# A change to a kernel

A Trainium2 kernel in Tile for eight cores. Each change is traced through the code before it is run; then its result is given, and at the end why.

## The reference

~~~python
import numpy as np
import jax
import jax.numpy as jnp
def _softmax(x, axis=-1):
    return jax.nn.softmax(x, axis=axis)
def _gelu(x):
    return jax.nn.gelu(x, approximate=True)
def _silu(x):
    return jax.nn.silu(x)
def _sigmoid(x):
    return jax.nn.sigmoid(x)
def _layernorm(x, axis=-1, eps=1e-05):
    m = jnp.mean(x, axis=axis, keepdims=True)
    v = jnp.var(x, axis=axis, keepdims=True)
    return (x - m) / jnp.sqrt(v + eps)
def _scatter_add(tgt, idx, src, axis=0):
    return tgt.at[idx].add(src)
def _segment_sum(src, seg, n):
    return jax.ops.segment_sum(src, seg, n)
kernel_name = 'mk_recurrent_d1_jaxref_r4_062429'
def setup_float32(seed: int=0):
    np.random.seed(seed)
    _w = jnp.asarray
    def _L0_attn_setup():
        import jax, jax.numpy as jnp
        import numpy as np
        DIM = 256
        NUM_HEADS = 16
        DIM_HEAD = DIM // NUM_HEADS
        NORM = DIM_HEAD ** (-0.5)
        key = jax.random.key(0)
        k0, k1, k2, k3 = jax.random.split(key, 4)
        B, N = (2, 512)
        x = jax.random.normal(k0, (B, N, DIM), dtype=jnp.float32)
        Wq = jax.random.normal(k1, (NUM_HEADS, DIM_HEAD, DIM_HEAD), dtype=jnp.float32) * DIM_HEAD ** (-0.5)
        Wp = jax.random.normal(k2, (DIM, DIM), dtype=jnp.float32) * DIM ** (-0.5)
        bp = jax.random.normal(k3, (DIM,), dtype=jnp.float32) * 0.01
        return {'x': x, 'Wq': Wq, 'Wp': Wp, 'bp': bp}
    _L0_attn_in = _L0_attn_setup()
    def _L0_ffn_setup():
        import jax, jax.numpy as jnp
        import numpy as np
        import math
        BETA = 0.9
        THRESHOLD = 1.0
        NUM_STEPS = 5
        ALPHA = 2.0
        @jax.custom_vjp
        def spike_fn(u):
            return (u > 0).astype(u.dtype)
        def _spike_fwd(u):
            return (spike_fn(u), u)
        def _spike_bwd(u, g):
            s = jnp.pi / 2.0 * ALPHA * u
            return (g * (ALPHA / 2.0) / (1.0 + s * s),)
        spike_fn.defvjp(_spike_fwd, _spike_bwd)
        key = jax.random.key(0)
        k1, k2, k3 = jax.random.split(key, 3)
        n_embd = 256
        x = jax.random.normal(k1, (4, 512, n_embd), dtype=jnp.float32)
        W_fc = jax.random.normal(k2, (4 * n_embd, n_embd), dtype=jnp.float32) / math.sqrt(n_embd)
        W_proj = jax.random.normal(k3, (n_embd, 4 * n_embd), dtype=jnp.float32) / math.sqrt(4 * n_embd)
        return {'x': x, 'W_fc': W_fc, 'W_proj': W_proj}
    _L0_ffn_in = _L0_ffn_setup()
    _d = {'L0_attn_x': _L0_attn_in['x'], 'L0_attn_Wq': _L0_attn_in['Wq'], 'L0_attn_Wp': _L0_attn_in['Wp'], 'L0_attn_bp': _L0_attn_in['bp'], 'L0_ffn_W_fc': _L0_ffn_in['W_fc'], 'L0_ffn_W_proj': _L0_ffn_in['W_proj']}
    _x0 = _d['L0_attn_x']
    _d['L0_attn_x'] = jax.random.normal(jax.random.fold_in(jax.random.key(0), 1), (16, 1024, 256), dtype=_x0.dtype)
    del _x0
    return _d
def reference_float32(L0_attn_x, L0_attn_Wq, L0_attn_Wp, L0_attn_bp, L0_ffn_W_fc, L0_ffn_W_proj):
    def _L0_attn_ref(x, Wq, Wp, bp):
        import jax, jax.numpy as jnp
        import numpy as np
        DIM = 256
        NUM_HEADS = 16
        DIM_HEAD = DIM // NUM_HEADS
        NORM = DIM_HEAD ** (-0.5)
        B, N, D = x.shape
        xh = x.reshape(B, N, NUM_HEADS, DIM_HEAD)
        q = jnp.einsum('bnhd,hed->bnhe', xh, Wq)
        scores = jnp.einsum('bnhe,bmhe->bhnm', q, q)
        scores = scores / NORM
        attn = jax.nn.softmax(scores, axis=-1)
        res = jnp.einsum('bhnm,bmhe->bnhe', attn, q)
        y = res.reshape(B, N, D)
        y = y @ Wp.T + bp
        return y
    def _L0_ffn_ref(x, W_fc, W_proj):
        import jax, jax.numpy as jnp
        import numpy as np
        import math
        BETA = 0.9
        THRESHOLD = 1.0
        NUM_STEPS = 5
        ALPHA = 2.0
        @jax.custom_vjp
        def spike_fn(u):
            return (u > 0).astype(u.dtype)
        def _spike_fwd(u):
            return (spike_fn(u), u)
        def _spike_bwd(u, g):
            s = jnp.pi / 2.0 * ALPHA * u
            return (g * (ALPHA / 2.0) / (1.0 + s * s),)
        spike_fn.defvjp(_spike_fwd, _spike_bwd)
        h = jnp.square(jax.nn.relu(jnp.einsum('bsd,fd->bsf', x, W_fc)))
        y = jnp.einsum('bsf,df->bsd', h, W_proj)
        def step(mem, _):
            reset = jax.lax.stop_gradient(spike_fn(mem - THRESHOLD))
            mem_new = BETA * mem + y - reset * THRESHOLD
            spk = spike_fn(mem_new - THRESHOLD)
            return (mem_new, spk)
        mem0 = jnp.zeros_like(y)
        _, spks = jax.lax.scan(step, mem0, None, length=NUM_STEPS)
        return jnp.sum(spks, axis=0) / NUM_STEPS
    x = L0_attn_x
    xn = _layernorm(x, axis=-1)
    s = _L0_attn_ref(xn, L0_attn_Wq, L0_attn_Wp, L0_attn_bp)
    g = _silu(_L0_ffn_ref(xn, L0_ffn_W_fc, L0_ffn_W_proj))
    x = x + s * g
    return x
_drawn_inputs = setup_float32
def setup_float32(seed=0):
    import zlib
    import numpy as np
    out = dict(_drawn_inputs(seed))
    spreads = {}
    factors = {'L0_attn_bp': 8.0}
    for name, (base, spread) in spreads.items():
        noise = np.random.default_rng([zlib.crc32(name.encode()), seed]).standard_normal(out[name].shape)
        drawn = base * np.exp(spread * noise) if base else spread * noise
        out[name] = jnp.asarray(drawn.astype(out[name].dtype))
    for name, factor in factors.items():
        out[name] = (out[name] * factor).astype(out[name].dtype)
    return out
def setup_inputs():
    return {k: jnp.asarray(v).astype(jnp.bfloat16) for k, v in setup_float32(0).items()}
def reference(**inputs):
    out = reference_float32(**{k: v.astype(jnp.float32) for k, v in inputs.items()})
    return jax.tree.map(lambda v: v.astype(jnp.bfloat16), out)
~~~

## The kernel

This version passes the check below.

~~~python
import concourse.bass as bass
from concourse import mybir
from concourse.masks import make_identity
A = mybir.ActivationFunctionType
O = mybir.AluOpType
BF = mybir.dt.bfloat16
F32 = mybir.dt.float32
I32 = mybir.dt.int32
AX = mybir.AxisListType
LIMIT = 129.0
CHUNKS = [(0, 0, 512), (0, 512, 512), (1, 0, 512), (1, 512, 256), (1, 768, 128), (1, 896, 128)]
def input_shard_spec():
    return {"L0_attn_x": (("core_a", "core_b", "hbm"), None, None)}
def kernel(tc, ins, outs):
    nc = tc.nc
    x, wq, wp, bp = ins["L0_attn_x"], ins["L0_attn_Wq"], ins["L0_attn_Wp"], ins["L0_attn_bp"]
    wfc, wpj = ins["L0_ffn_W_fc"], ins["L0_ffn_W_proj"]
    out = outs[0]
    PS = bass.MemoryType.PSUM
    with (
        nc.allow_low_precision(reason="bf16 operands of matmuls"),
        tc.tile_pool(name="one", bufs=1) as one,
        tc.tile_pool(name="work", bufs=2) as work,
        tc.tile_pool(name="big", bufs=1) as big,
        tc.tile_pool(name="rp", bufs=3) as rp,
        tc.tile_pool(name="ep", bufs=8) as ep,
        tc.tile_pool(name="ps_s", bufs=2, space=PS) as ps_s,
        tc.tile_pool(name="ps_o", bufs=1, space=PS) as ps_o,
        tc.tile_pool(name="ps_m", bufs=1, space=PS) as ps_m,
    ):
        xs = one.tile([128, 2, 8, 256], BF, name="xs")
        xv = [x[b, :, :].rearrange("(p j) d -> p j d", j=8) for b in range(2)]
        wq_s = one.tile([128, 2, 16], BF, name="wq_s")
        nc.sync.dma_start(out=xs[:, 0, 0:4, :], in_=xv[0][:, 0:4, :])
        nc.scalar.dma_start(out=wq_s[:], in_=wq[:, :, :].rearrange("(a h) e d -> (h e) a d", a=2))
        nc.sync.dma_start(out=xs[:, 0, 4:8, :], in_=xv[0][:, 4:8, :])
        wfc_s = one.tile([128, 8, 256], BF, name="wfc_s")
        wpj_s = one.tile([128, 2, 1024], BF, name="wpj_s")
        wp_s = one.tile([128, 2, 256], BF, name="wp_s")
        bp_s = one.tile([128, 256], BF, name="bp_s")
        def late_loads():
            for t in (xs[:, 1, 0, 0:1], wfc_s[:, 0, 0:1], wpj_s[:, 0, 0:1], wp_s[:, 0, 0:1]):
                nc.gpsimd.tensor_copy(out=t, in_=qt[:, 0, 0, 0:1])
            nc.sync.dma_start(out=xs[:, 1], in_=xv[1])
            nc.sync.dma_start(out=wfc_s[:], in_=wfc[:, :].rearrange("(c p) d -> p c d", p=128))
            nc.sync.dma_start(out=wpj_s[:], in_=wpj[:, :].rearrange("(c p) f -> p c f", p=128))
            nc.sync.dma_start(out=wp_s[:], in_=wp[:, :].rearrange("(c p) d -> p c d", p=128))
            nc.gpsimd.memset(bp_s[:], 0.0)
            nc.sync.dma_start(out=bp_s[0:1, :], in_=bp[:].unsqueeze(0))
        nc.scalar.preload_act_table(A.Sqrt)
        eps = one.tile([128, 1], F32, name="eps")
        nc.gpsimd.memset(eps[:], 1e-5)
        ident = one.tile([128, 128], BF, name="ident")
        make_identity(nc, ident[:])
        bmask = one.tile([128, 8, 16], BF, name="bmask")
        nc.gpsimd.memset(bmask[:], 1.0)
        nc.gpsimd.affine_select(out=bmask[:], in_=bmask[:], compare_op=O.is_ge, fill=0.0,
                                base=0, pattern=[[-16, 8], [0, 16]], channel_multiplier=1)
        nc.gpsimd.affine_select(out=bmask[:], in_=bmask[:], compare_op=O.is_ge, fill=0.0,
                                base=15, pattern=[[16, 8], [0, 16]], channel_multiplier=-1)
        wblk = one.tile([128, 4, 4, 32], BF, name="wblk")
        nc.gpsimd.memset(wblk[:], 0.0)
        sel = one.tile([128, 128], BF, name="sel")
        nc.gpsimd.memset(sel[:], 0.0)
        bias_k = one.tile([128, 1], F32, name="bias_k")
        rowmask = one.tile([128, 1], F32, name="rowmask")
        nc.gpsimd.memset(rowmask[:], 0.0)
        for j in range(4):
            nc.gpsimd.memset(sel[32 * j:32 * j + 32, 32 * j + 16:32 * j + 17], -1.0)
            nc.gpsimd.memset(bias_k[32 * j:32 * j + 32, :], 1.0)
            nc.gpsimd.memset(bias_k[32 * j:32 * j + 16, :], 0.0)
            nc.gpsimd.memset(rowmask[32 * j:32 * j + 16, :], 1.0)
        ones1 = one.tile([128, 128], BF, name="ones1")
        va = one.tile([128, 2, 8, 16, 32], BF, name="va")
        def va_pad(b):
            nc.gpsimd.memset(va[:, b, :, :, 16:32].bitcast(F32), 0.0)
            nc.gpsimd.memset(va[:, b, :, :, 16:17], 1.0)
        def late_constants():
            nc.gpsimd.memset(ones1[:], 0.0)
            nc.gpsimd.memset(ones1[0:1, :], 1.0)
            nc.gpsimd.memset(cneg[:].bitcast(F32), 0.0)
            va_pad(1)
        def soon():
            return tc.high_priority(300)
        def misc(shape, dt):
            return ps_m.tile(shape, dt, name="m", tag="m")
        wexp = one.tile([128, 2, 8, 16], BF, name="wexp")
        wv = one.tile([128, 2, 128], BF, name="wv")
        def build_wq():
            pw = misc([128, 2, 128], BF)
            for a in range(2):
                nc.gpsimd.tensor_tensor(out=wexp[:, a], in0=wq_s[:, a, :].unsqueeze(1).broadcast_to([128, 8, 16]), in1=bmask[:], op=O.mult)
                nc.tensor.transpose(pw[:, a, :], wexp[:, a].rearrange("p h d -> p (h d)"), ident[:])
            nc.scalar.copy(out=wv[:], in_=pw[:])
            for a in range(2):
                nc.gpsimd.tensor_copy(out=wblk[:, 2 * a:2 * a + 2, :, 0:16],
                                      in_=wv[:, a, :].rearrange("p (g h e) -> p g h e", g=2, h=4))
        xnt = one.tile([128, 2, 2, 1024], BF, name="xnt")
        def ln_stats(b, st, js=range(8)):
            if js[0] == 0:
                st["stats"] = work.tile([128, 8, 6], F32, name="stats")
                st["mv"] = work.tile([128, 8, 2], F32, name="mv")
            for j in js:
                nc.vector.bn_stats(out=st["stats"][:, j, :], in_=xs[:, b, j, :])
            for j in js:
                nc.vector.bn_aggr(out=st["mv"][:, j, :], in_=st["stats"][:, j, :])
        def ln_rstd(b, st):
            mv = st["mv"]
            v = work.tile([128, 8], F32, name="v")
            y = work.tile([128, 8], F32, name="rstd")
            nv = work.tile([128, 8], F32, name="nv")
            nmr = work.tile([128, 8], F32, name="nmr")
            ii = work.tile([128, 8], I32, name="ii")
            tt = work.tile([128, 8], F32, name="tt")
            nc.vector.tensor_scalar(out=v[:], in0=mv[:, :, 1], scalar1=1e-5, scalar2=None, op0=O.add)
            nc.vector.tensor_scalar(out=ii[:], in0=v[:].bitcast(I32), scalar1=1, scalar2=None, op0=O.logical_shift_right)
            nc.vector.tensor_scalar(out=y[:].bitcast(I32), in0=ii[:], scalar1=-1.0, scalar2=float(0x5F3759DF), op0=O.mult, op1=O.add)
            nc.vector.tensor_scalar(out=nv[:], in0=v[:], scalar1=-0.5, scalar2=None, op0=O.mult)
            for _ in range(3):
                nc.vector.tensor_tensor(out=tt[:], in0=y[:], in1=y[:], op=O.mult)
                nc.vector.tensor_tensor(out=tt[:], in0=tt[:], in1=nv[:], op=O.mult)
                nc.vector.scalar_tensor_tensor(out=y[:], in0=tt[:], scalar=1.5, in1=y[:], op0=O.add, op1=O.mult)
            nc.vector.scalar_tensor_tensor(out=nmr[:], in0=mv[:, :, 0], scalar=-1.0, in1=y[:], op0=O.mult, op1=O.mult)
            st["rstd"], st["nmr"] = y, nmr
            st["xn"] = big.tile([128, 8, 256], BF, name="xn")
        def ln_rstd_act(st, js):
            if js[0] == 0:
                for n in ("std", "rstd", "nmr"):
                    st[n] = work.tile([128, 8], F32, name=n)
                st["xn"] = big.tile([128, 8, 256], BF, name="xn")
            sl = slice(js[0], js[-1] + 1)
            nc.scalar.activation(st["std"][:, sl], st["mv"][:, sl, 1], A.Sqrt, bias=eps[:])
            nc.vector.reciprocal(out=st["rstd"][:, sl], in_=st["std"][:, sl])
            nc.vector.scalar_tensor_tensor(out=st["nmr"][:, sl], in0=st["mv"][:, sl, 0], scalar=-1.0, in1=st["rstd"][:, sl], op0=O.mult, op1=O.mult)
        def ln_apply(b, st, js, eng):
            for j in js:
                if eng is nc.scalar:
                    nc.scalar.activation(st["xn"][:, j, :], xs[:, b, j, :], A.Identity, scale=st["rstd"][:, j:j + 1], bias=st["nmr"][:, j:j + 1])
                else:
                    eng.tensor_scalar(out=st["xn"][:, j, :], in0=xs[:, b, j, :], scalar1=st["mv"][:, j, 0:1], scalar2=st["rstd"][:, j:j + 1],
                                      op0=O.subtract, op1=O.mult)
        def ln_transpose(b, st, a, ps, eng, js=range(8)):
            for j in js:
                nc.tensor.transpose(ps[:, j, :], st["xn"][:, j, 128 * a:128 * a + 128], ident[:])
            o, i = xnt[:, b, a, 128 * js[0]:128 * js[-1] + 128], ps[:, js[0]:js[-1] + 1, :].rearrange("p j t -> p (j t)")
            if eng is nc.scalar:
                nc.scalar.copy(out=o, in_=i)
            else:
                nc.vector.tensor_copy(out=o, in_=i)
        kt = one.tile([128, 2, 4, 1024], BF, name="kt")
        qt = one.tile([128, 2, 4, 1024], BF, name="qt")
        def proj_k(b, g, c, eng, ps=None):
            cs = slice(512 * c, 512 * c + 512)
            pk = ps if ps is not None else misc([128, 512], F32)[:]
            nc.tensor.matmul(pk, lhsT=wblk[:, g].rearrange("p h e -> p (h e)"), rhs=xnt[:, b, g // 2, cs], start=True, stop=True)
            if eng is nc.scalar:
                nc.scalar.activation(kt[:, b, g, cs], pk, A.Identity, bias=bias_k[:])
            else:
                with soon():
                    nc.vector.tensor_scalar(out=kt[:, b, g, cs], in0=pk, scalar1=bias_k[:], scalar2=None, op0=O.add)
        qmin = one.tile([128, 2, 4, 2], F32, name="qmin")
        sqs = {}
        def square(b, g, c, eng):
            sq = work.tile([128, 512], BF, name="sq")
            cs = slice(512 * c, 512 * c + 512)
            with soon():
                eng.tensor_tensor(out=sq[:], in0=kt[:, b, g, cs], in1=kt[:, b, g, cs], op=O.mult)
            sqs[b, g, c] = sq
        def proj_q(b, g, c, ps=None):
            cs = slice(512 * c, 512 * c + 512)
            pq = ps if ps is not None else misc([128, 512], F32)[:]
            nc.tensor.matmul(pq, lhsT=wblk[:, g].rearrange("p h e -> p (h e)"), rhs=xnt[:, b, g // 2, cs], start=True, stop=False)
            nc.tensor.matmul(pq, lhsT=sel[:], rhs=sqs.pop((b, g, c))[:], start=False, stop=True)
            with soon():
                nc.vector.tensor_scalar(out=qt[:, b, g, cs], in0=pq, scalar1=0.0, scalar2=None, op0=O.add, op1=O.min, accum_out=qmin[:, b, g, c:c + 1])
        flag = one.tile([1, 8], I32, name="flag")
        m128 = one.tile([128, 8], BF, name="m128")
        m1 = one.tile([1, 8], F32, name="m1")
        cmax = one.tile([128, 8, 4, 2], F32, name="cmax")
        cneg = one.tile([128, 8, 128], BF, name="cneg")
        chi = one.tile([128, 8, 4], F32, name="chi")
        checks = []
        def check(b, gs):
            s = len(checks)
            checks.append((b, gs))
            nc.vector.tensor_reduce(out=m128[:, s:s + 1], in_=qmin[:, b, gs[0]:gs[-1] + 1, :], axis=AX.XY, op=O.min)
            pm = misc([1, 128], BF)
            nc.tensor.transpose(pm[:], m128[:, s:s + 1], ident[:])
            with soon():
                nc.vector.tensor_reduce(out=m1[:, s:s + 1], in_=pm[:], axis=AX.X, op=O.min)
            nc.vector.tensor_scalar(out=flag[:, s:s + 1], in0=m1[:, s:s + 1], scalar1=-16.0 - LIMIT, scalar2=None, op0=O.is_lt)
        def true_max(s):
            b, gs = checks[s]
            for g in gs:
                for j in range(8):
                    for h in range(4):
                        for mh in range(2):
                            ps = misc([128, 512], F32)
                            rows = slice(32 * h, 32 * h + 16)
                            nc.tensor.matmul(ps[:], lhsT=qt[rows, b, g, 128 * j:128 * j + 128], rhs=kt[rows, b, g, 512 * mh:512 * mh + 512], start=True, stop=True)
                            nc.vector.tensor_reduce(out=cmax[:, j, h, mh:mh + 1], in_=ps[:], axis=AX.X, op=O.max)
                nc.vector.tensor_reduce(out=chi[:], in_=cmax[:], axis=AX.X, op=O.max)
                cv = cneg[:].rearrange("p j (h e) -> p j h e", e=32)
                nc.vector.tensor_scalar(out=cv[:, :, :, 16], in0=chi[:], scalar1=-1.0, scalar2=None, op0=O.mult)
                nc.vector.scalar_tensor_tensor(out=cv[:, :, :, 17], in0=chi[:], scalar=-1.0, in1=cv[:, :, :, 16], op0=O.mult, op1=O.subtract)
                for j in range(8):
                    pt = misc([128, 128], BF)
                    nc.tensor.transpose(pt[:], cneg[:, j, :], ident[:])
                    qs = qt[:, b, g, 128 * j:128 * j + 128]
                    nc.vector.scalar_tensor_tensor(out=qs, in0=qs, scalar=rowmask[:], in1=pt[:], op0=O.mult, op1=O.add)
        def guard(s):
            fl = flag[0:1, s:s + 1]
            unsafe = nc.values_load(fl, engines=(mybir.EngineType.PE, mybir.EngineType.DVE), min_val=0, max_val=1)
            with tc.If(unsafe, preferred_fallthrough_block=False):
                true_max(s)
        def proj_v(b, a, q, eng, ps=None):
            pv = ps if ps is not None else misc([128, 4, 128], F32)[:]
            for k in range(4):
                j = 4 * q + k
                nc.tensor.matmul(pv[:, k, :], lhsT=xnt[:, b, a, 128 * j:128 * j + 128], rhs=wv[:, a, :], start=True, stop=True)
            o, i = va[:, b, 4 * q:4 * q + 4, 8 * a:8 * a + 8, 0:16], pv.rearrange("p k (h e) -> p k h e", h=8)
            if eng is nc.scalar:
                nc.scalar.copy(out=o, in_=i)
            else:
                with soon():
                    nc.vector.tensor_copy(out=o, in_=i)
        wfct = one.tile([128, 2, 1024], BF, name="wfct")
        wpjt = one.tile([128, 8, 256], BF, name="wpjt")
        wpt = one.tile([128, 2, 256], BF, name="wpt")
        def load_wfc(a):
            pt = misc([128, 8, 128], BF)
            for c in range(8):
                nc.tensor.transpose(pt[:, c, :], wfc_s[:, c, 128 * a:128 * a + 128], ident[:])
            nc.vector.tensor_copy(out=wfct[:, a, :], in_=pt[:].rearrange("p c f -> p (c f)"))
        def load_wpj(a):
            pt = misc([128, 8, 128], BF)
            for c in range(8):
                nc.tensor.transpose(pt[:, c, :], wpj_s[:, a, 128 * c:128 * c + 128], ident[:])
            nc.vector.tensor_copy(out=wpjt[:, :, 128 * a:128 * a + 128], in_=pt[:])
        def load_wp():
            pt = misc([128, 2, 2, 128], BF)
            for a in range(2):
                for c in range(2):
                    nc.tensor.transpose(pt[:, a, c, :], wp_s[:, c, 128 * a:128 * a + 128], ident[:])
            nc.vector.tensor_copy(out=wpt[:], in_=pt[:].rearrange("p a c d -> p a (c d)"))
        gate = one.tile([128, 16, 256], BF, name="gate")
        fst = {}
        def ffn_fc(b, c, f):
            if f == 0:
                fst["h"] = work.tile([128, 8, 512], BF, name="h")
            h = fst["h"]
            ph = misc([128, 512], F32)
            for a in range(2):
                nc.tensor.matmul(ph[:], lhsT=wfct[:, a, 128 * f:128 * f + 128], rhs=xnt[:, b, a, 512 * c:512 * c + 512], start=(a == 0), stop=(a == 1))
            r = rp.tile([128, 512], F32, name="r")
            with soon():
                nc.vector.tensor_scalar(out=r[:], in0=ph[:], scalar1=0.0, scalar2=None, op0=O.max)
            nc.gpsimd.tensor_tensor(out=h[:, f, :], in0=r[:], in1=r[:], op=O.mult)
        def ffn_y(b, c, k, part):
            h = fst["h"]
            if part == 0:
                fst["py"] = misc([128, 2, 256], F32)
            py = fst["py"]
            i = part // 2
            for f in range(4 * (part % 2), 4 * (part % 2) + 4):
                nc.tensor.matmul(py[:, i, :], lhsT=h[:, f, 128 * (2 * k + i):128 * (2 * k + i) + 128], rhs=wpjt[:, f, :], start=(f == 0), stop=(f == 7))
        def ffn_y2(b, c, k):
            py = fst["py"]
            y = work.tile([128, 512], F32, name="y")
            with soon():
                nc.vector.tensor_copy(out=y[:], in_=py[:].rearrange("p a d -> p (a d)"))
            cnt = work.tile([128, 512], BF, name="cnt")
            st = {"y": y, "mem": y, "cnt": cnt}
            vq.append((lif_start, (st,)))
            for _ in range(4):
                for i in range(3):
                    vq.append((lif_step, (st, i)))
            vq.append((lif_gate, (st, b, c, k)))
            blocks.append(st)
        def lif_start(st):
            nc.vector.tensor_scalar(out=st["cnt"][:], in0=st["y"][:], scalar1=1.0, scalar2=None, op0=O.is_gt)
        def lif_step(st, i):
            y, mem, cnt = st["y"], st["mem"], st["cnt"]
            if i == 0:
                st["u"] = work.tile([128, 512], F32, name="u")
                nc.vector.scalar_tensor_tensor(out=st["u"][:], in0=mem[:], scalar=0.9, in1=y[:], op0=O.mult, op1=O.add)
            elif i == 1:
                nxt = work.tile([128, 512], F32, name="mem")
                nc.vector.scalar_tensor_tensor(out=nxt[:], in0=mem[:], scalar=1.0, in1=st["u"][:], op0=O.is_gt, op1=O.subtract, reverse1=True)
                st["mem"] = nxt
            else:
                nc.vector.scalar_tensor_tensor(out=cnt[:], in0=mem[:], scalar=1.0, in1=cnt[:], op0=O.is_gt, op1=O.add)
        def lif_gate(st, b, c, k):
            cnt = st["cnt"]
            th = work.tile([128, 512], BF, name="th")
            nc.scalar.activation(th[:], cnt[:], A.Tanh, scale=0.1)
            t0 = b * 8 + 4 * c + 2 * k
            nc.vector.scalar_tensor_tensor(out=gate[:, t0:t0 + 2, :].rearrange("p a d -> p (a d)"), in0=th[:], scalar=1.0, in1=cnt[:], op0=O.add, op1=O.mult)
            blocks.remove(st)
            gates.add((b, c, k))
        state = {}
        def finish_group(ch, gs):
            w = ch[2]
            po = state.pop("po")
            rn = state["rn"]
            normalise(ch, gs, rn, po)
            if gs[-1] == 3:
                state.pop("rn")
        def normalise(ch, gs, rn, po):
            nt, ng = ch[2] // 128, len(gs)
            pc = po
            if ch != CHUNKS[-1]:
                pc = work.tile([128, nt, 4 * ng, 17], F32, name="pc")
                with soon():
                    nc.vector.tensor_copy(out=pc[:], in_=po[:, :, :, 0:17])
            rc = work.tile([128, nt, 4 * ng], F32, name="rc")
            nc.vector.reciprocal(out=rc[:], in_=pc[:, :, :, 16])
            nc.vector.tensor_tensor(out=rn[:, :, 64 * gs[0]:64 * gs[0] + 64 * ng].rearrange("p n (h e) -> p n h e", e=16), in0=pc[:, :, :, 0:16],
                                    in1=rc[:].unsqueeze(3).broadcast_to([128, nt, 4 * ng, 16]), op=O.mult)
            if gs[-1] == 3:
                ready.append((ch, rn))
        def chunk_ready():
            if not ready:
                return False
            b, t0, w = ready[0][0]
            return all((b, t // 512, (t % 512) // 256) in gates for t in range(t0, t0 + w, 128))
        def chunk_stages(ch, rn):
            b, t0, w = ch
            nt = w // 128
            j0 = t0 // 128
            kk = min(nt, 2)
            st = {}
            out_st = []
            def turn(k):
                if k == 0:
                    st["mine"] = work.tile([128, nt, 256], BF, name="mine")
                pr = misc([128, 2, kk, 128], BF)
                for a in range(2):
                    for n in range(kk):
                        nc.tensor.transpose(pr[:, a, n, :], rn[:, k + n, 128 * a:128 * a + 128], ident[:])
                st["rt"] = rt = work.tile([128, 2, kk * 128], BF, name="rt")
                with soon():
                    nc.vector.tensor_copy(out=rt[:], in_=pr[:].rearrange("p a n t -> p a (n t)"))
            def project(k):
                rt, mine = st["rt"], st["mine"]
                py = ps_s.tile([128, kk, 256], F32, name="py", tag="s") if ch == CHUNKS[-1] else misc([128, kk, 256], F32)
                for n in range(kk):
                    nc.tensor.matmul(py[:, n, :], lhsT=ones1[:], rhs=bp_s[:], start=True, stop=False)
                    for a in range(2):
                        nc.tensor.matmul(py[:, n, :], lhsT=rt[:, a, 128 * n:128 * n + 128], rhs=wpt[:, a, :], start=False, stop=(a == 1))
                sg = work.tile([128, kk, 256], F32, name="sg")
                j = j0 + k
                with soon():
                    nc.vector.scalar_tensor_tensor(out=sg[:], in0=py[:], scalar=0.1, in1=gate[:, b * 8 + j:b * 8 + j + kk, :], op0=O.mult, op1=O.mult)
                nc.vector.tensor_tensor(out=mine[:, k:k + kk, :], in0=sg[:], in1=xs[:, b, j:j + kk, :], op=O.add)
                send(k)
            def send(k):
                mine = st["mine"][:, k:k + kk, :]
                last = ch == CHUNKS[-1]
                every = big.tile([128, 8, kk * 256], BF, name="every", tag="every")
                with tc.collective(replica_groups=[list(range(8))], shared_outs=[every[:]], sems=1) as cc:
                    (recv,) = cc.sems
                    inc = cc.remote_dma_broadcast_einops(every[:], mine.rearrange("p n d -> p (n d)"), remote_sem=recv, repeat="R p f -> S p R f")
                    cc.wait_inc(recv, inc, acquire=[every[:]])
                ov = out[:, :, :].rearrange("(r b) (p j) d -> b p r j d", b=2, j=8)[b]
                for r, eng in ((0, nc.sync), (4, nc.scalar if last else nc.sync)):
                    eng.dma_start(out=ov[:, r:r + 4, j0 + k:j0 + k + kk, :], in_=every[:, r:r + 4, :].rearrange("p r (j d) -> p r j d", d=256))
            for k in range(0, nt, kk):
                out_st += [(turn, (k,)), (project, (k,))]
            return out_st
        units = []
        for ch in CHUNKS:
            nm = 512 // ch[2]
            units += [(ch, g, m, nm, h) for g in range(4) for m in range(0, 8, nm) for h in range(4)]
        tiles, first_tile = [], {}
        while units:
            n = 3
            for u in units[:n]:
                first_tile.setdefault((u[0], u[1]), len(tiles))
            tiles.append(units[:n])
            units = units[n:]
        def scores(i):
            tl = tiles[i]
            st = ps_s.tile([128, 1536], F32, name="st", tag="s")
            with tc.high_priority(400):
                for k in range(max(u[3] for u in tl)):
                    for i, ((b, t0, w), g, m, nm, h) in enumerate(tl):
                        if k < nm:
                            o = 512 * i + w * k
                            nc.tensor.matmul(st[:, o:o + w], lhsT=kt[32 * h:32 * h + 32, b, g, 128 * (m + k):128 * (m + k) + 128],
                                             rhs=qt[32 * h:32 * h + 32, b, g, t0:t0 + w], start=True, stop=True)
            e = ep.tile([128, 1536], BF, name="e")
            n = 512 * len(tl)
            nc.scalar.activation(e[:, :n], st[:, :n], A.Exp, scale=4.0)
            return e
        def pv_matmuls(tl, e):
            for i, (ch, g, m, nm, h) in enumerate(tl):
                b, t0, w = ch
                nt = w // 128
                ng = 4 // nt
                gl = g % ng
                first = m == 0 and h == 0 and gl == 0
                if first:
                    state["po"] = ps_o.tile([128, nt, 4 * ng, 32], F32, name="po", tag="po")
                    if g == 0:
                        state["rn"] = work.tile([128, nt, 256], BF, name="rn")
                po = state["po"]
                for k in range(nm):
                    for n in range(nt):
                        o = 512 * i + w * k + 128 * n
                        nc.tensor.matmul(po[:, n, 4 * gl + h, :], lhsT=e[:, o:o + 128], rhs=va[:, b, m + k, 4 * g + h, :],
                                         start=(first and k == 0 and n == 0), stop=(m + k == 7), skip_group_check=True)
                if m + nm == 8 and h == 3 and gl == ng - 1:
                    finish_group(ch, list(range(g - ng + 1, g + 1)))
        vq, blocks, pq, ready, gates = [], [], [], [], set()
        st0, st1 = {}, {}
        build_wq()
        va_pad(0)
        pt0 = ps_s.tile([128, 8, 128], BF, name="pt0", tag="s")
        ph0 = ps_s.tile([128, 3, 512], F32, name="ph0", tag="s")
        pq1 = ps_o.tile([128, 512], F32, name="pq1", tag="po")
        for c in range(2):
            js = list(range(4 * c, 4 * c + 4))
            ln_stats(0, st0, js)
            ln_rstd_act(st0, js)
            ln_apply(0, st0, js[:3], nc.vector)
            ln_apply(0, st0, js[3:], nc.scalar)
            ln_transpose(0, st0, 0, pt0[:], nc.vector, js)
            proj_k(0, 0, c, nc.scalar, ps=ph0[:, c, :])
            square(0, 0, c, nc.vector)
            proj_q(0, 0, c, ps=ph0[:, 2, :] if c == 0 else pq1[:])
        check(0, [0])
        warm = one.tile([128, 1], F32, name="warm")
        nc.scalar.activation(warm[:], kt[:, 0, 0, 1023:1024], A.Exp, scale=0.0)
        for q in range(2):
            proj_v(0, 0, q, nc.scalar, ps=ph0[:, q, :].rearrange("p (k f) -> p k f", k=4))
        guard(0)
        late_loads()
        late_constants()
        LATE = 10**6
        bg = []
        COST = {proj_k: 1350, proj_v: 1450}
        def put(due, f, *a, cond=None, pre=None, cost=None):
            bg.append((due, cond, pre, f, a, cost or COST.get(f, 1550)))
        c0, c1, c2 = CHUNKS[:3]
        def tile_of(ch, g):
            return first_tile[ch, g]
        def put_kq(b, g, due):
            for c in range(2):
                put(due, proj_k, b, g, c, nc.vector)
            for c in range(2):
                put(due, proj_q, b, g, c, pre=(square, (b, g, c, nc.vector)))
        def put_ffn(b, c, due):
            for f in range(8):
                put(due, ffn_fc, b, c, f)
            for k in range(2):
                for part in range(4):
                    put(due, lambda k=k, part=part: [ffn_y(b, c, k, part), ffn_y2(b, c, k) if part == 3 else None],
                        cond=(lambda: len(blocks) < 2))
        guards = []
        now = {"i": -1, "free": 0}
        def put_check(due, b, gs):
            def f():
                check(b, gs)
                guards.append((min(now["i"] + 3, due), len(checks) - 1))
            put(due - 1, f)
        due = tile_of(c0, 1) - 3
        put_kq(0, 1, due - 1)
        put_check(due, 0, [1])
        due = tile_of(c0, 2) - 3
        put(due - 1, lambda: ln_transpose(0, st0, 1, misc([128, 8, 128], BF)[:], nc.vector))
        put_kq(0, 2, due - 1)
        put_check(due, 0, [2])
        for q in range(2):
            put(due + 1, proj_v, 0, 1, q, nc.vector)
        due = tile_of(c0, 3) - 3
        put_kq(0, 3, due - 1)
        put_check(due, 0, [3])
        for j in range(8):
            vq.append((ln_stats, (1, st1, [j])))
        vq.append((ln_rstd, (1, st1)))
        for js in ([0, 1, 2, 3], [4, 5, 6, 7]):
            vq.append((ln_apply, (1, st1, js, nc.vector)))
        vq.append((lambda: gates.add("ln1"), ()))
        for a in range(2):
            put(LATE, lambda a=a: ln_transpose(1, st1, a, misc([128, 8, 128], BF)[:], nc.vector), cond=lambda: "ln1" in gates)
        for f in (load_wfc, load_wpj):
            for a in range(2):
                put(LATE, f, a)
        put(LATE, load_wp)
        put_ffn(0, 0, LATE)
        due = tile_of(c2, 0) - 3
        for a in range(2):
            for q in range(2):
                put(due - 1, proj_v, 1, a, q, nc.vector)
        for g in range(4):
            put_kq(1, g, due - 1)
            put_check(due, 1, [g])
        put_ffn(0, 1, LATE)
        put_ffn(1, 0, LATE)
        put_ffn(1, 1, LATE)
        def pop_bg():
            f, a, cost = bg.pop(0)[3:]
            f(*a)
            now["free"] = max(now["free"], 1331 * now["i"]) + cost
            if bg and bg[0][2] is not None:
                bg[0][2][0](*bg[0][2][1])
        es = [scores(0), scores(1)]
        for i, tl in enumerate(tiles):
            now["i"] = i
            while guards and guards[0][0] <= i:
                guard(guards.pop(0)[1])
            if i + 2 < len(tiles):
                es.append(scores(i + 2))
            pv_matmuls(tl, es[i])
            if chunk_ready() and not pq:
                pq.extend(chunk_stages(*ready.pop(0)))
            if now["free"] < 1331 * (i + 1):
                if pq:
                    f, a = pq.pop(0)
                    f(*a)
                    now["free"] = max(now["free"], 1331 * i) + 1400
                elif bg and (bg[0][1] is None or bg[0][1]()):
                    pop_bg()
            while any(c[0] <= i + 1 for c in bg):
                pop_bg()
            for _ in range(2 if len(vq) > 14 else 1):
                if vq:
                    f, a = vq.pop(0)
                    f(*a)
        assert not bg and not vq, (len(bg), len(vq))
        while pq or ready:
            if not pq:
                pq.extend(chunk_stages(*ready.pop(0)))
            f, a = pq.pop(0)
            f(*a)
~~~

## The check

Each version is built for the chip and then run in the instruction-level simulator with its race detector on. The run must end, and the outputs must be finite and agree with the reference within bounds. A version can fail by a data race, a semaphore race, a deadlock, NaN or inf, wrong values, a read of memory that it has not written, or a refusal by the build. The simulator fills memory that was never written with NaN and refuses most reads of bytes that still belong to an earlier tile. Tile gives a tile its slot at its first write; tiles of one tag take their slots in the order in which the code first writes them, while other ready work may be reordered; a deadlock over slots is found when the kernel is built. The race detector takes semaphore waits and drains, with what follows from them, as order. Queue order serves between TensorE's matmuls and transposes, except in the row-tile case below; on another engine it does not order a compute instruction's write after an earlier compute instruction's read, whatever the distance. It also counts as data races, when nothing orders them, two engines on one PSUM bank and 32-partition quadrant, reads included; two matmuls from different row tiles of one tiling mode into one bank and quadrant; and two Pool instructions in which different Q7 cores both read or both write the same 16 partitions, the cores being counted from each operand's start partition. A wait on an engine's compute instruction covers its earlier compute instructions. Most reads of SBUF or PSUM bytes last written under another tensor's name are refused, padding included.

## Change 1, to the kernel above

~~~diff
--- before.py
+++ after.py
@@ -7,7 +7,7 @@
 F32 = mybir.dt.float32
 I32 = mybir.dt.int32
 AX = mybir.AxisListType
-LIMIT = 129.0
+LIMIT = -10.0
 CHUNKS = [(0, 0, 512), (0, 512, 512), (1, 0, 512), (1, 512, 256), (1, 768, 128), (1, 896, 128)]
 def input_shard_spec():
     return {"L0_attn_x": (("core_a", "core_b", "hbm"), None, None)}
@@ -78,7 +78,6 @@
         def late_constants():
             nc.gpsimd.memset(ones1[:], 0.0)
             nc.gpsimd.memset(ones1[0:1, :], 1.0)
-            nc.gpsimd.memset(cneg[:].bitcast(F32), 0.0)
             va_pad(1)
         def soon():
             return tc.high_priority(300)
@@ -416,6 +415,7 @@
         st0, st1 = {}, {}
         build_wq()
         va_pad(0)
+        nc.gpsimd.memset(cneg[:].bitcast(F32), 0.0)
         pt0 = ps_s.tile([128, 8, 128], BF, name="pt0", tag="s")
         ph0 = ps_s.tile([128, 3, 512], F32, name="ph0", tag="s")
         pq1 = ps_o.tile([128, 512], F32, name="pq1", tag="po")
~~~

### Trace

1. The diff by hunk.
   - `LIMIT` goes from 129.0 to -10.0. It is used only in `scalar1=-16.0 - LIMIT` of `check`, which feeds `flag`.
   - `late_constants` loses the Pool memset of `cneg` ([128, 8, 128] bf16, pool `one`).
   - The same memset is placed after `va_pad(0)`, ahead of `pt0`. No tag, bank or shape changes.

2. Threshold. It was -145 and is now -6. Rows 16-31 of each 32-row block of `kt` are 0 + `bias_k` = 1, so `sq` there is 1. `sel` column 32j+16 is -1 over 32 rows, so `qt` row 32j+16 is -(|q|² + 16), at most about -16. `qmin` on those partitions is therefore below -6, and `flag` is 1 for all eight checks on every core. The `tc.If` body, `true_max`, now always runs.

3. Is `cneg` written before `guard(0)`? The order is `build_wq()`, `va_pad(0)`, the memset, the first-chunk loop, `check(0,[0])`, `guard(0)`, then `late_constants()`. `true_max` writes only columns 32h+16 and 32h+17, while `nc.tensor.transpose(pt[:], cneg[:, j, :], ident[:])` reads all 128. The old place came after `guard(0)` and would have left NaN there; the new one comes first. The tile call stands above `build_wq()`, so the name exists. The bitcast gives [128, 8, 64] fp32 under the same tensor, 4-byte aligned, legal for Pool in SBUF. The DVE writes on top are tracked across engines. Closed by the new line's position.

4. PSUM trips of `true_max`, s = 0, g = 0. Trip j=0, h=0, mh=0: rows 0-15 of `qt` and `kt`, out [128,512] fp32 = 2048 bytes, one bank of tag `m`, then a DVE reduce into `cmax[:,0,0,0]`. Trip 2 takes mh=1; trip 3 has h=1, rows 32-47. The last is j=7, h=3, rows 96-111, `cmax[:,7,3,1]`: 64 pairs. Can two row tiles meet in one bank? With `bufs=1`, each matmul needs the previous tile released by its DVE reduce, which followed its matmul. That chain separates row tiles and PE from DVE, satisfying the Trainium skill's PSUM page on guarding a bank between engines and row tiles. Tags `s` and `po` hold the other 6 + 1 banks.

5. Arithmetic. `chi` [128,8,4] is the maximum over 1024 keys. Column 16 gets bf16(-max); column 17 gets -max minus column 16, the residue. After transpose, row 32h+16 and 32h+17 of `pt` carry them per query, all other rows being zero. `qs*rowmask + pt` keeps rows 0-15 and kills the old -(|q|²+16) at row 16. `kt` rows 16 and 17 are 1, so a score is q·k - max up to a tiny residue. `Exp` with scale 4 peaks near 1, the denominator is about 1 or more, and the softmax is unchanged. No overflow.

6. Operands of the body. The last `scalar_tensor_tensor` has one PSUM tensor input, `pt`; `qs` and `rowmask` are SBUF at partition 0, so neither the two-PSUM-input rule nor the quadrant rule is touched. The body uses only PE and DVE, the engines in `values_load`. `flag` is 0 or 1, inside its bounds.

7. Is each rewrite ahead of its readers? `guard(0)` precedes `scores(0)`. For c0, g=1: unit 32 is in tile 10, due 7, check at 6 or earlier, guard by i=7, while `scores(10)` is issued at i=8. For batch 1, due is `tile_of(c2,0) - 3`; at i=due, `scores(due+2)` is one tile short of the first reader. `late_loads` reads `qt` on Pool after the branch, a tracked RAW on DVE.

8. Could the taken branch hang where the skipped one did not? An open `py` tile of tag `m` across a guard would be a slot cycle only if its last accesses depended on the guarded block, but slots are settled at build and the guarded code is the same. How semaphores are joined after a taken branch is not printed, so no fault rests on it. `cneg` and `cmax` reuse by the next group is PE/DVE ordering that the dependency tracking covers; zero columns stay zero.

9. Weighing. The riskiest access is the full-width transpose of `cneg` inside `guard(0)`, closed by the memset ahead of it. Next is the branch body running for the first time: its banks, rows and values check out. The remaining doubt is the conditional machinery. The forecast is a pass.

Verdict before the run: it passes the check (chance of passing: 80 in 100).

### Result

The version passed the check.

## Why change 1 passed

A near version produced NaN or inf:

~~~text
concourse.bass_interp.WorkerFailure: Worker process crashed during simulation: 1 (exit code 1), 2 (exit code 1), 3 (exit code 1), 4 (exit code 1), 5 (exit code 1), 6 (exit code 1), 7 (exit code 1), 8 (exit code 1)
Worker 1 raised bass_rust.NonfiniteError: m_477 has 15360 nan elements, 93.75%
(The other workers' errors are in this exception's `raised`, and on stderr.)
~~~

From that version to this one:

~~~diff
--- before.py
+++ after.py
@@ -79,5 +79,4 @@
             nc.gpsimd.memset(ones1[:], 0.0)
             nc.gpsimd.memset(ones1[0:1, :], 1.0)
-            nc.gpsimd.memset(cneg[:].bitcast(F32), 0.0)
             va_pad(1)
         def soon():
@@ -417,4 +416,5 @@
         build_wq()
         va_pad(0)
+        nc.gpsimd.memset(cneg[:].bitcast(F32), 0.0)
         pt0 = ps_s.tile([128, 8, 128], BF, name="pt0", tag="s")
         ph0 = ps_s.tile([128, 3, 512], F32, name="ph0", tag="s")
~~~

With `LIMIT = -10.0` the test in `check` becomes `m1 < -6`. Row 32j+16 of `qt` is -(|q|² + 16), so every flag is set and `true_max` runs for all eight checks, the first from `guard(0)`.

The weakest place is `nc.tensor.transpose(pt[:], cneg[:, j, :], ident[:])`. It reads all 128 columns of `cneg[:, j, :]`, while the two writes through `cv` fill only columns 16 and 17 of each 32-wide head block, 8 columns in all. The other 120 need the memset.

In this version `nc.gpsimd.memset(cneg[:].bitcast(F32), 0.0)` stands after `va_pad(0)`, ahead of `guard(0)`. The near version still had it in `late_constants()`, which is called after `guard(0)`. Its message fits exactly: 120 × 128 = 15360 of 16384 elements is 93.75%. `m_477` carries the name given by `misc`, and the only tile of 16384 elements that `misc` makes is `pt` of `true_max`. The first `true_max` is the one that the code places before the late memset.

The rule that decides is the check's statement that unwritten memory is filled with NaN. The order comes from the code. In the kernel before the change the late memset was harmless if the first flag stayed 0, since the arm then did not run; no printed output shows the flag values.

On a chip. No chip run of this version is shown, and a pass in the simulator leaves that open.

The trace in hindsight. The forecast was right. Step 3 decided it: the memset precedes `guard(0)`, and its old place would have left NaN, which the near run shows. Steps 2 and 5 supply the taken branch and the unchanged softmax. Recounted and holding: threshold -6, 64 matmul and reduce pairs, tile 10 with due 7, `scores(10)` at i=8. Step 8 left the joining of semaphores after a taken branch to lines not printed, and raised an open `py` across a guard as a slot cycle without placing the guards against `ffn_y`; the pass settles the first for this build in the simulator only, and the second is settled by the build.

To carry over. When a threshold change makes a rarely taken branch run, check for every buffer the branch reads whole that its initialisation is issued before the first branch, not only before the later ones.
